# Conditioned transformer block with causal attention and gated experts

A Trainium2 kernel in raw Bass, and a series of changes to it. Each change is traced through the code, then its result is given.

The kernel computes one transformer block per batch element: a modulated norm, causal attention over 16 heads, a second modulated norm and gated experts, with residual additions. Each engine runs its own queue through `iterations`, which walks batches in a software pipeline of 16 slots, one head of `scores` and `exp` per slot, with the row maxima running eight slots ahead. Score chunks use PSUM banks 0 to 2, row maxima banks 3 and 4, the weighted sums bank 5 and all other products of the batch loop the `MISC` banks from 6 on. Extra rows of `qs` and `kz` carry the position bias, the negated row maximum and a coarse causal mask into the score product. Hand-written semaphores, counted per batch and step, order every transfer and every reuse of a buffer or bank.

## The inputs

The reference program's inputs, by name, type and shape:

~~~text
L0_attn_x: float32 [32, 512, 256]
L0_attn_w_qkv: float32 [768, 256]
L0_attn_b_qkv: float32 [768]
L0_attn_w_out: float32 [256, 256]
L0_attn_b_out: float32 [256]
L0_ffn_gate_W: float32 [8, 256]
L0_ffn_expert_W: float32 [8, 256, 256]
L0_ffn_out_W: float32 [256, 256]
L0_c: float32 [32, 256]
L0_wmod: float32 [256, 1536]
~~~

## The kernel

This version passes the check below. Parts that the changes do not touch are left out, as marked.

~~~python
from contextlib import ExitStack
import numpy as np
import concourse.bass as bass
from concourse import mybir
F32 = mybir.dt.float32
F16 = mybir.dt.float16
BF16 = mybir.dt.bfloat16
ALU = mybir.AluOpType
ACT = mybir.ActivationFunctionType
AX = mybir.AxisListType
P = 128
WS = 16.0
FS = 4 * WS * WS
QONE = 64.0
EPS = 1e-5
TOP_P = 0.3
SLOTS = 16
PE_ORDER = "01a2sbwc"
ACT_ORDER = "0s12"
DVE_ORDER = "Saboc"
LOADS = 13
TURNED_AT, ROWS_AT, SET_DVE = 17, 25, 33
SET_PE = 2
AUG = 18
STACK_DMAS = 10
def build(nc, x, w_qkv, b_qkv, w_out, b_out, gate_w, expert_w, out_w, cond, wmod,
          ident_d, mask_qk_d, kaug_d, qaug_d, out):
    NB, S, D = x.shape
    H, HD = 16, 16
    QT = S // P
    DC = D // P
    E = gate_w.shape[0]
    HP = H // 2
    assert (S, D, QT, DC) == (512, 256, 4, 2) and E == 8
    ctx = ExitStack()
    with ctx:
        def sb(name, shape, dt):
            return ctx.enter_context(nc.sbuf_tensor(name, shape, dt))
        def sem(name):
            return ctx.enter_context(nc.semaphore(name))
        def dram(name, shape, dt):
            return nc.dram_tensor(name, shape, dt, kind="Internal").ap()
        ps = ctx.enter_context(nc.psum_tensor("ps", [P, 8, 512], F32))
        ST, MX, PVB, MISC = 0, 3, 5, 6
# ... lines 45 to 119 left out
        def lend(rows, *dims):
            size = int(np.prod(dims))
            got = spare[0:rows, taken[0]:taken[0] + size]
            taken[0] += size
            if len(dims) == 2:
                got = got.rearrange("p (a b) -> p a b", a=dims[0])
            if len(dims) == 3:
                got = got.rearrange("p (a b c) -> p a b c", a=dims[0], b=dims[1])
            return got
# ... lines 129 to 142 left out
        def sm(name):
            if name not in s:
                s[name] = sem(name)
            return s[name]
# ... lines 147 to 160 left out
        def wait(eng, name, value, passed=None):
            if isinstance(value, int) and value <= 0:
                return
            eng.wait_ge(s[name], value)
            if passed and not isinstance(value, int):
                eng.sem_inc(s[passed], 1)
        SIDE = {
# ... lines 168 to 183 left out
        READ = {"ta": ("hha_ready", 2), "qk": ("qk_lo", 4), "mt": ("nm_ready", 4), "t2": ("hhc_ready", 2),
                "gate": ("gate_step", 8), "moe": ("zs_ready", 4), "v": ("v_evicted", 2), "out": ("ot_ready", 2)}
        def live(b):
            return not isinstance(b, int) or 0 <= b < NB
        def iterations(eng, one, first=-2):
            for i in range(first, 2):
                one(i)
            with eng.Fori(2, NB - 2) as i:
                one(i)
            for i in range(NB - 2, NB + 2):
                one(i)
        def side(i, t):
            for name, n, off, bank in SIDE.get(t, []):
                if live(i + off):
                    yield name, n, i + off, bank
        def before(i, t, pos, bank):
            order = [(u, q, st) for u in sorted(SIDE) for q, st in enumerate(SIDE[u])]
            at = [n for n, (u, q, _) in enumerate(order) if (u, q) == (t, pos)][0]
            for back in range(1, 3 * len(order)):
                laps, n = divmod(at - back, len(order))
                name, idx, off, bk = order[n][2]
                if bk == bank and live(i + off + laps):
                    return name, idx, i + off + laps
                if bk == bank and isinstance(i, int) and i + off + laps < 0 and laps < -1:
                    return None
            return None
        def max_at(i, t):
            return (i + 1, t - 8) if t >= 8 else (i, t + 8)
        CHUNK = [[(0, 0, 1), (1, 1, 1), (2, 2, 1), (3, 3, 1)], [(0, 1, 3), (2, 3, 1)], [(1, 2, 2)]]
        PCOL = {0: 4 * P, 1: 8 * P, 2: 7 * P}
        MPART = [[3], [2, 0], [1]]
        @block.sync
        def _(sp):
            n = [0]
            def ld(dst, src, **kw):
                sp.dma_start(dst, src, **kw).then_inc(s["ld_w"], 16)
                n[0] += 1
            ld(ident[:], ident_d)
            ld(wq_nat, w_qkv.rearrange("(k p) d -> p k d", p=P))
            ld(wo_nat, w_out.rearrange("(k p) d -> p k d", p=P))
            ld(ow_nat, out_w.rearrange("(k p) d -> p k d", p=P))
            for e in range(2):
                ld(ex_nat[:, e], expert_w[e].rearrange("(k p) d -> p k d", p=P))
            ld(g_nat, gate_w)
            ld(c_nat, cond)
            ld(wm_nat, wmod.rearrange("(k p) n -> p k n", p=P))
            ld(m_nat, mask_qk_d)
            ld(b_raw, b_qkv[0:2 * D].rearrange("(c p) -> p c", p=P), allow_slow_non_contiguous=True)
            ld(bv[:], b_qkv[2 * D:3 * D].rearrange("(c p) -> p c", p=P), allow_slow_non_contiguous=True)
            ld(bo_bc, b_out.rearrange("(o d) -> o d", o=1).broadcast_to([NB, D]))
            assert n[0] == LOADS, n[0]
            sp.wait_ge(s["set_ready"], 2)
            sp.dma_start(kz[0:AUG, :, :], kaug_d).then_inc(s["kaug_loaded"], 16)
            sp.dma_start(qs[0:AUG, :, :], qaug_d).then_inc(s["kaug_loaded"], 16)
            wait(sp, "set_dve", ROWS_AT, "passed_sp")
            sp.dma_start(rows_d, mrow).then_inc(s["rows_stored"], 16)
            sp.wait_ge(s["rows_stored"], 16)
            sp.wait_ge(s["kaug_loaded"], 32)
            wait(sp, "set_dve", SET_DVE, "passed_sp")
            wait(sp, "set_pe", SET_PE, "passed_sp")
            wait(sp, "set_ready", 2, "passed_sp")
            def load_a(b):
                wait(sp, "xna_ready", b * QT, "passed_sp")
                sp.dma_start(xa[:], x[b].rearrange("(t p) d -> p t d", p=P)).then_inc(s["xa_loaded"], 16)
                wait(sp, "hha_ready", b * 2, "passed_sp")
                sp.dma_start(mod_a[:], modT[:, b, 0:4]).then_inc(s["moda_loaded"], 16)
            def store_qk(b, n):
                wait(sp, "qk_lo", b * 4 + n + 1, "passed_sp")
                for g in (n // 2 * 2, n // 2 * 2 + 1):
                    wait(sp, f"stack_loaded{g}", b * STACK_DMAS * 16, "passed_sp")
                sp.dma_start(qk_d[n % 2, n // 2].rearrange("l p t -> p l t"), qk_st[:, n % 2]).then_inc(
                    s[f"qk_stored{n}"], 16)
            def load_stack(b, g):
                c, at = g // 2, 64 * (g % 2)
                wait(sp, f"qk_stored{2 * c}", (b + 1) * 16, "passed_sp")
                wait(sp, f"qk_stored{2 * c + 1}", (b + 1) * 16, "passed_sp")
                wait(sp, "st_ready", b * 48 - 48 + 12 * (g + 1), "passed_sp")
                done = s[f"stack_loaded{g}"]
                pr = slice(2 * g, 2 * g + 2)
                sp.dma_start(qs[1:3, pr, :], zrow[:].rearrange("p (a t) -> p a t", a=2)).then_inc(done, 16)
                for r, part in enumerate((0, 0, 1)):
                    sp.dma_start(qs[32 * (r + 1):32 * (r + 2), pr, :],
# ... lines 266 to 272 left out
            def store_negm(b, g):
                wait(sp, "nm_ready", b * 4 + g + 1, "passed_sp")
                wait(sp, "aug_loaded", (b * 4 + g) * 16, "passed_sp")
                sp.dma_start(negm_d[g], negm[:]).then_inc(s["nm_stored"], 16)
            def load_aug(b, g):
                wait(sp, "nm_stored", (b * 4 + g + 1) * 16, "passed_sp")
                sp.dma_start(qs[1:3, 2 * g:2 * g + 2, :],
                             negm_d[g].rearrange("(a j t) c -> j a (t c)", a=2, j=2)).then_inc(s["aug_loaded"], 16)
            def store_ou(b, g):
                wait(sp, "ou_ready", b * 4 + g + 1, "passed_sp")
                wait(sp, "oc_loaded", b * 32, "passed_sp")
                wait(sp, "zc_loaded", b * 16, "passed_sp")
                sp.dma_start(ou_d[P * g:P * (g + 1), :], ou[:, g, :]).then_inc(s["ou_stored"], 16)
            def load_o(b):
                wait(sp, "ou_stored", (b + 1) * 64, "passed_sp")
                wait(sp, "zr_ready", b, "passed_sp")
                sp.dma_start(zc[:], ou_d.rearrange("(h r) (u t) -> h r u t", r=32, u=4)[:, 16]).then_inc(
                    s["zc_loaded"], 16)
                wait(sp, "om_ready", b, "passed_sp")
                for c in range(DC):
                    src = ou_d.rearrange("(c h r) t -> c h r t", c=DC, r=32)[c, :, 0:HD, :]
                    sp.dma_start(oc[:, c, :], src).then_inc(s["oc_loaded"], 16)
            def store_rz(b):
                wait(sp, "zr_ready", b + 1, "passed_sp")
                wait(sp, "rz_loaded", b * 32, "passed_sp")
                sp.dma_start(rz_d.rearrange("h (u t) -> (h u) t", u=4), zr[:]).then_inc(s["rz_stored"], 16)
            def load_rz(b):
                wait(sp, "rz_stored", (b + 1) * 16, "passed_sp")
                for c in range(DC):
                    src = rz_d[8 * c:8 * c + 8, :].rearrange("h (o t) -> h o t", o=1).broadcast_to([8, HD, S])
                    sp.dma_start(rz[:, c, :], src).then_inc(s["rz_loaded"], 16)
            def load_c(b):
                wait(sp, "xg_ready", b, "passed_sp")
                sp.dma_start(xc[:], x[b].rearrange("(t p) d -> p t d", p=P)).then_inc(s["xc_loaded"], 16)
            def load_ga(b):
                wait(sp, "ot_ready", b * 2, "passed_sp")
                src = rows_d[bass.ds(b, 1), 0:2 * D].rearrange("o (k d) -> o k d", k=2).broadcast_to([P, 2, D])
                sp.dma_start(ga_bc[:], src).then_inc(s["ga_loaded"], 16)
            def load_gb(b):
                wait(sp, "zg_ready", b * 2, "passed_sp")
                sp.dma_start(gb_bc[:], rows_d[bass.ds(b, 1), 2 * D:3 * D].broadcast_to([P, D])).then_inc(
                    s["gb_loaded"], 16)
            def load_modc(b):
                wait(sp, "hhc_ready", b * 2, "passed_sp")
                sp.dma_start(mod_c[:], modT[:, b, 4:8]).then_inc(s["modc_loaded"], 16)
            def store_res(b):
                wait(sp, "res_ready", (b + 1) * 2, "passed_sp")
                sp.dma_start(out[b].rearrange("(t p) d -> p t d", p=P), res[:]).then_inc(s["res_stored"], 16)
            SP = {
# ... lines 322 to 336 left out
            def one(i):
                for t in range(SLOTS):
                    for f, n, off in SP.get(t, []):
                        if live(i + off):
                            f(*([i + off] if n is None else [i + off, n]))
            iterations(sp, one)
            wait(sp, "res_stored", NB * 16, "passed_sp")
        @block.tensor
        def _(pe):
            mm = nc.tensor.matmul
            pe.wait_ge(s["ld_w"], LOADS * 16)
            def turn(n, src, rows=P):
                return nc.tensor.transpose(ps[:, n // 4, (n % 4) * P:(n % 4) * P + rows], src, ident[0:rows, 0:rows])
            for c in range(DC):
                for k in range(6):
                    turn(c * 6 + k, wq_nat[:, k, c * P:(c + 1) * P])
                for k in range(DC):
                    turn(12 + c * 2 + k, wo_nat[:, k, c * P:(c + 1) * P])
                    turn(16 + c * 2 + k, ow_nat[:, k, c * P:(c + 1) * P])
            pe.wait_ge(s["set_act"], 1)
            pe.wait_ge(s["set_dve"], 4)
            for c in range(DC):
                turn(20 + c, g_nat[:, c * P:(c + 1) * P], E)
                x_ = turn(22 + c, c_silu[:, c * P:(c + 1) * P], NB)
            x_.then_inc(s["set_pe"], 1)
            pe.wait_ge(s["set_dve"], TURNED_AT)
            for c in range(DC):
                for e in range(2):
# ... lines 365 to 367 left out
            for n, part in enumerate((1, 0, 4, 3)):
                for c in range(DC):
                    for k in range(DC):
                        col = part * D + c * P
                        mm(ps[:, 0, (2 * n + c) * NB:(2 * n + c + 1) * NB], wm_nat[:, k, col:col + P],
                           c_silu_t[:, k, :], start=(k == 0), stop=(k == DC - 1))
            for n, part in enumerate((2, 5)):
                for k in range(DC):
                    x_ = mm(ps[0:NB, 1, n * D:(n + 1) * D], c_silu_t[:, k, :],
                            wm_nat[:, k, part * D:(part + 1) * D], start=(k == 0), stop=(k == DC - 1))
            x_.then_inc(s["set_pe"], 1)
            pe.wait_ge(s["set_dve"], SET_DVE)
            pe.wait_ge(s["set_ready"], 2)
            pe.wait_ge(s["kaug_loaded"], 32)
            def products(dst, pairs, last_sem=None):
                for n, (a, b) in enumerate(pairs):
                    x_ = mm(dst, a, b, start=(n == 0), stop=(n == len(pairs) - 1))
                return x_
            def side_step(name, n, b, bank, prev):
                if prev is not None:
                    pname, pn, pb = prev
                    rd, per = READ[pname]
                    wait(pe, rd, pb * per + (2 if pname == "gate" else pn + 1))
                dst = ps[:, MISC + bank, :]
                if name == "ta":
                    wait(pe, "xna_ready", (b + 1) * QT)
                    for t in range(QT):
                        x_ = nc.tensor.transpose(dst[:, t * P:(t + 1) * P], xn_a[:, t, n * P:(n + 1) * P], ident[:])
                    x_.then_inc(s["ta_ready"], 1)
                elif name == "t2":
                    wait(pe, "xnc_ready", (b + 1) * QT)
                    for t in range(QT):
                        x_ = nc.tensor.transpose(dst[:, t * P:(t + 1) * P], xn_c[:, t, n * P:(n + 1) * P], ident[:])
                    x_.then_inc(s["t2_ready"], 1)
                elif name == "qk":
                    wait(pe, "hla_ready", (b + 1) * 2)
                    col = (n % 2) * D + (n // 2) * P
                    w = slice(col, col + P)
# ... lines 406 to 419 left out
                elif name == "mt":
                    wait(pe, "mx_read", b * 48 + 12 * (n + 1))
                    nc.tensor.transpose(dst[0:16, 0:P], mxt[:, n, :], ident[:]).then_inc(s["mt_ready"], 1)
                elif name == "out":
                    wait(pe, "ol_ready", (b + 1) * 2)
                    for u in range(2):
                        t = slice((2 * n + u) * P, (2 * n + u + 1) * P)
# ... lines 427 to 442 left out
                elif name == "moe":
# ... lines 444 to 448 left out
                    products(dst, pairs).then_inc(s["moe_ready"], 1)
            def scores(b, h, n):
                if h % 4 == 0 and n == 0:
                    wait(pe, "aug_loaded", (b * 4 + h // 4 + 1) * 16)
                wait(pe, "exp_done", b * 48 + 3 * h + n - 2)
                col = 0
                for kt, qt, w in CHUNK[n]:
                    x_ = mm(ps[:, ST + n, col:col + w * P], kz[:, h, kt * P:(kt + 1) * P],
                            qs[:, h // 2, qt * P:(qt + w) * P], start=True, stop=True)
                    col += w * P
                x_.then_inc(s["st_ready"], 1)
            def row_scores(b, h, n):
                if h % 4 == 0 and n == 0:
                    wait(pe, f"stack_loaded{h // 4}", (b + 1) * STACK_DMAS * 16)
                wait(pe, "mx_read", b * 48 + 3 * h + n - 1)
                bank = MX + (3 * h + n) % 2
                col = 0
                for qt in MPART[n]:
                    w = (qt + 1) * P
                    mm(ps[:, bank, col:col + w], qs[:, h // 2, qt * P:(qt + 1) * P], kz[:, h, 0:w],
                       start=True, stop=False)
                    x_ = mm(ps[:, bank, col + w - P:col + w], identb[:], mask_qk[:], start=False, stop=True)
                    col += w
                x_.then_inc(s["mx_ready"], 1)
            def weigh(b, g, kt):
                if kt == 0:
                    wait(pe, "exp_done", b * 48 + 12 * (g + 1))
                    wait(pe, "masked", b * 16 + 4 * (g + 1))
                    wait(pe, "va_ready", b * 4 + g + 1)
                    wait(pe, "ou_ready", b * 4 + g)
                for j in range(4):
                    h = 4 * g + j
                    x_ = mm(ps[32 * j:32 * j + 32, PVB, kt * P:(kt + 1) * P], va[:, kt, h, :],
                            prob[:, h % 8, kt * P:(kt + 1) * P], start=(kt == 0), stop=(kt == QT - 1))
                if kt < QT - 1:
                    for j in range(4):
                        h = 4 * g + j
                        w = (QT - 1 - kt) * P
                        x_ = mm(ps[32 * j:32 * j + 32, PVB, (kt + 1) * P:S], va[:, kt, h, :],
                                prob[:, h % 8, PCOL[kt]:PCOL[kt] + w], start=False, stop=False)
                x_.then_inc(s["pv_done"], 1)
            def one(i):
                for t in range(SLOTS):
                    bm, hm = max_at(i, t)
                    bp = i if t >= 4 else i - 1
                    for what in PE_ORDER:
                        if what in "012" and live(i):
                            scores(i, t, int(what))
                        if what in "abc" and live(bm):
                            row_scores(bm, hm, "abc".index(what))
                        if what == "s":
                            for pos, (name, n, off, bank) in enumerate(SIDE.get(t, [])):
                                if live(i + off):
                                    side_step(name, n, i + off, bank, before(i, t, pos, bank))
                        if what == "w" and live(bp):
                            weigh(bp, (t // 4 - 1) % 4, t % 4)
            iterations(pe, one)
        @block.scalar
        def _(act):
            act.wait_ge(s["ld_w"], LOADS * 16)
            nc.scalar.activation(c_exp, c_nat, ACT.Exp, scale=-1.0).then_inc(s["set_act"], 1)
            wait(act, "set_dve", SET_DVE)
            wait(act, "set_ready", 2)
            wait(act, "rows_stored", 16)
            def exp(b, h, n):
                if n == 0 and h % 4 == 0:
                    wait(act, "pv_done", b * 16 + h - 4)
                wait(act, "st_ready", b * 48 + 3 * h + n + 1)
                at, w = [(0, 512), (512, 512), (1024, 256)][n]
                nc.scalar.activation(prob[:, h % 8, at:at + w], ps[:, ST + n, 0:w], ACT.Exp,
                                     scale=1.0 / FS).then_inc(s["exp_done"], 1)
            def turned(b, n, bank, ready, mod, loaded, hf, hh, hf_sem, hh_sem, hl_sem, users):
                wait(act, ready, b * 2 + n + 1)
                wait(act, loaded, (b + 1) * 16)
                wait(act, hl_sem, b * 2)
                for name, per in users:
                    wait(act, name, b * per)
                src = ps[:, MISC + bank, :]
                nc.scalar.activation(hf[:, n, :], src, ACT.Identity, bias=mod[:, 2 + n:3 + n],
                                     scale=mod[:, n:n + 1]).then_inc(s[hf_sem], 1)
                nc.scalar.activation(hh[:, n, :], src, ACT.Identity, bias=mod[:, 2 + n:3 + n],
                                     scale=mod[:, n:n + 1]).then_inc(s[hh_sem], 1)
            def side_step(name, n, b, bank):
                src = ps[:, MISC + bank, :]
                if name == "ta":
                    turned(b, n, bank, "ta_ready", mod_a, "moda_loaded", hf_a, hh_a, "hfa_ready", "hha_ready",
                           "hla_ready", [("v_ready", 2), ("qk_ready", 4)])
                elif name == "t2":
                    turned(b, n, bank, "t2_ready", mod_c, "modc_loaded", hf_c, hh_c, "hfc_ready", "hhc_ready",
                           "hlc_ready", [("moe_ready", 4)])
                elif name == "qk":
                    wait(act, "qk_ready", b * 4 + n + 1)
                    k = n % 2
                    if n >= 2:
                        wait(act, f"qk_stored{n - 2}", (b + 1) * 16)
                    else:
                        wait(act, f"qk_stored{n + 2}", b * 16)
                    nc.scalar.activation(qk_st[:, k, 0, :], src, ACT.Identity,
                                         bias=bqk[:, 2 * k + n // 2:2 * k + n // 2 + 1]).then_inc(s["qk_hi"], 1)
                elif name == "v":
                    wait(act, "v_ready", b * 2 + n + 1)
                    wait(act, "va_ready", b * 4)
                    nc.scalar.activation(vst[:, 2 * n:2 * n + 2, :], src.rearrange("p (u d) -> p u d", u=2),
                                         ACT.Copy, scale=1.0 / WS).then_inc(s["v_evicted"], 1)
                elif name == "mt":
                    wait(act, "mt_ready", b * 4 + n + 1)
                    wait(act, "nm_stored", (b * 4 + n) * 16)
                    nc.scalar.activation(negm[:], ps[0:16, MISC + bank, 0:P], ACT.Copy,
                                         scale=-1.0 / FS).then_inc(s["nm_ready"], 1)
                elif name == "moe":
                    wait(act, "moe_ready", b * 4 + n + 1)
                    wait(act, "scl_ready", b + 1)
                    wait(act, "zs_ready", b * 4)
                    nc.scalar.activation(z0[:, n, :], ps[:, MISC + bank, 0:D], ACT.Copy,
                                         scale=scl[:, 0, n:n + 1]).then_inc(s["z0_ready"], 1)
            def sums_out(b, g):
                wait(act, "pv_done", b * 16 + 4 * g + 4)
                if g == 0:
                    wait(act, "ou_stored", b * 64)
                nc.scalar.activation(ou[:, g, :], ps[:, PVB, :], ACT.Copy).then_inc(s["ou_ready"], 1)
            def gate_exp(b):
                wait(act, "gate_step", b * 8 + 2)
                wait(act, "gate_step", b * 8)
                nc.scalar.activation(gexp[:], gsub[:], ACT.Exp, scale=1.0 / WS).then_inc(s["gate_exp"], 1)
            def o_hi(b):
                wait(act, "om_ready", b + 1)
                wait(act, "out_ready", b * 2)
                wait(act, "ol_ready", b * 2)
                for c in range(DC):
                    nc.scalar.activation(oh[:, c, :], om[:, c, :], ACT.Identity,
                                         bias=bv[:, c:c + 1]).then_inc(s["oh_ready"], 1)
            def one(i):
                for t in range(SLOTS):
                    if t % 4 == 0:
                        bp = i if t >= 8 else i - 1
                        if live(bp):
                            sums_out(bp, (t // 4 - 2) % 4)
                    for what in ACT_ORDER:
                        if what in "012" and live(i):
                            exp(i, t, int(what))
                        if what == "s":
                            for name, n, b, bank in side(i, t):
                                side_step(name, n, b, bank)
                        if what == "S":
                            for name, n, b, bank in side(*((i, t - 1) if t else (i - 1, SLOTS - 1))):
                                side_step(name, n, b, bank)
                    if t == 6 and live(i - 2):
                        gate_exp(i - 2)
                    if t == 10 and live(i - 1):
                        o_hi(i - 1)
            iterations(act, one)
        @block.vector
        def _(dve):
            v = nc.vector
            k = [0]
            def step(ins):
                k[0] += 1
                ins.then_inc(s["set_dve"], 1)
                dve.wait_ge(s["set_dve"], k[0])
# ... lines 608 to 614 left out
            def split(hi, lo, src):
                step(v.tensor_scalar(hi, src, WS, None, ALU.mult))
                step(v.scalar_tensor_tensor(lo, src, WS, hi, ALU.mult, ALU.subtract))
# ... lines 618 to 634 left out
            step(v.tensor_scalar(g_abs, g_abs, 0.25, None, ALU.max))
            step(v.tensor_tensor(g_abs, g_abs, g_sgn, ALU.mult))
            step(v.tensor_scalar(mrow[:, 0:D], g_abs[:, 0:D], 1.0 / WS, None, ALU.mult))
            step(v.tensor_tensor(mrow[:, D:2 * D], g_abs[:, 0:D], bo_bc, ALU.mult))
            step(v.tensor_copy(mrow[:, 2 * D:3 * D], g_abs[:, D:2 * D]))
            assert k[0] == ROWS_AT, k[0]
            for n in range(4):
                src = ps[:, 0, 2 * n * NB:2 * (n + 1) * NB].rearrange("p (c b) -> p c b", c=2)
                step(v.tensor_scalar(modT[:, :, 2 * n:2 * n + 2].rearrange("p b c -> p c b"), src, 1.0 if n % 2 == 0 else 0.0, None, ALU.add))
            for c in range(DC):
                split(moe_hi[:, c, :], moe_lo[:, c, :], ps[:, 6 + c, :])
            assert k[0] == SET_DVE, k[0]
            dve.wait_ge(s["set_ready"], 2)
            dve.wait_ge(s["rows_stored"], 16)
            def stats(b, xt, st, mv, ve, nm, loaded, names, norm, rs):
                wait(dve, *loaded)
                wait(dve, norm, b * QT)
                s_st, s_ag, s_rdy = names
                for t in range(QT):
                    v.bn_stats(st[:, t, :], xt[:, t, :]).then_inc(s[s_st], 1)
                wait(dve, s_st, (b + 1) * QT, "passed_dve")
                for t in range(QT):
                    v.bn_aggr(mv[:, t, :], st[:, t, :]).then_inc(s[s_ag], 1)
                wait(dve, s_ag, (b + 1) * QT)
                wait(dve, rs, b)
                v.tensor_scalar(ve[:], mv[:, :, 1], EPS, None, ALU.add).then_inc(s[s_rdy], 1)
                v.tensor_scalar(nm[:], mv[:, :, 0], -1.0, None, ALU.mult).then_inc(s[s_rdy], 1)
            def lo_part(b, n, hf_sem, hh_sem, hl_sem, hf, hh, hl, users):
                wait(dve, hh_sem, b * 2 + n + 1)
                for name, per in users:
                    wait(dve, name, b * per)
                v.tensor_tensor(hl[:, n, :], hf[:, n, :], hh[:, n, :], ALU.subtract).then_inc(s[hl_sem], 1)
            def side_step(name, n, b, bank):
                src = ps[:, MISC + bank, :]
                if name == "ta":
                    lo_part(b, n, "hfa_ready", "hha_ready", "hla_ready", hf_a, hh_a, hl_a,
                            [("v_ready", 2), ("qk_ready", 4)])
                elif name == "t2":
                    lo_part(b, n, "hfc_ready", "hhc_ready", "hlc_ready", hf_c, hh_c, hl_c, [("moe_ready", 4)])
                elif name == "qk":
                    wait(dve, "qk_hi", b * 4 + n + 1)
                    kk = n % 2
                    v.scalar_tensor_tensor(qk_st[:, kk, 1, :], src, bqk[:, 2 * kk + n // 2:2 * kk + n // 2 + 1],
                                           qk_st[:, kk, 0, :], ALU.add, ALU.subtract).then_inc(s["qk_lo"], 1)
                elif name == "out":
                    wait(dve, "out_ready", b * 2 + n + 1)
                    wait(dve, "ga_loaded", (b + 1) * 16)
                    wait(dve, "x1_ready", b * 2)
                    v.tensor_tensor(ot[:, 2 * n:2 * n + 2, :], src.rearrange("p (u d) -> p u d", u=2),
                                    ga_bc[:, 0:1, :].broadcast_to([P, 2, D]), ALU.mult).then_inc(s["ot_ready"], 1)
                elif name == "gate":
                    gates(b, src)
                elif name == "moe":
                    wait(dve, "z0_ready", b * 4 + n + 1)
                    wait(dve, "zg_ready", b * 2)
                    v.scalar_tensor_tensor(zs[:, n, :], ps[:, MISC + bank, D:2 * D], scl[:, 1, n:n + 1], z0[:, n, :],
                                           ALU.mult, ALU.add).then_inc(s["zs_ready"], 1)
            def gates(b, src):
                N = 8
                def did(m):
                    wait(dve, "gate_step", b * N + m)
                lg = src[:, 0:QT * E].rearrange("p (t e) -> p t e", t=QT)
                def bc(a):
                    return a[:].rearrange("p (t o) -> p t o", o=1).broadcast_to([P, QT, E])
# ... lines 699 to 718 left out
                v.scalar_tensor_tensor(scl[:, 1, :], gcnt[:], 1.0 / WS, gp[:, :, 1], ALU.mult,
                                       ALU.mult).then_inc(s["scl_ready"], 1)
            def maxima(b, h, n):
                g, j = h // 4, h % 4
                if n == 0 and j == 0:
                    wait(dve, "mt_ready", b * 4 + g - 3)
                wait(dve, "mx_ready", b * 48 + 3 * h + n + 1)
                bank = MX + (3 * h + n) % 2
                col = 0
                for qt in MPART[n]:
                    w = (qt + 1) * P
                    x_ = v.tensor_reduce(mxt[:, g, 4 * j + qt:4 * j + qt + 1], ps[:, bank, col:col + w], AX.X, ALU.max)
                    col += w
                x_.then_inc(s["mx_read"], 1)
            def invert(b):
                wait(dve, "zc_loaded", (b + 1) * 16)
                wait(dve, "rz_stored", b * 16)
                v.reciprocal(zr[:], zc[:]).then_inc(s["zr_ready"], 1)
            def normalise(b):
                wait(dve, "oc_loaded", (b + 1) * 32)
                wait(dve, "rz_loaded", (b + 1) * 32)
                wait(dve, "ol_ready", b * 2)
                v.tensor_tensor(om[:], oc[:], rz[:], ALU.mult).then_inc(s["om_ready"], 1)
            def o_lo(b):
                wait(dve, "oh_ready", b * 2 + 2)
                wait(dve, "out_ready", b * 2)
                for c in range(DC):
                    v.scalar_tensor_tensor(ol[:, c, :], om[:, c, :], bv[:, c:c + 1], oh[:, c, :], ALU.add,
                                           ALU.subtract).then_inc(s["ol_ready"], 1)
            def other(i, t):
                if t == 1 and live(i - 2):
                    stats(i - 2, x1, st_c, mv_c, ve_c, nm_c, ("x1_ready", (i - 2 + 1) * 2),
                          ("lnc_stats", "lnc_aggr", "lnc_ready"), "xnc_ready", "rsc_ready")
                if t == 12 and live(i + 2):
                    stats(i + 2, xa, st_a, mv_a, ve_a, nm_a, ("xa_loaded", (i + 2 + 1) * 16),
                          ("lna_stats", "lna_aggr", "lna_ready"), "xna_ready", "rsa_ready")
                if t == 7 and live(i - 1):
                    invert(i - 1)
                if t == 10 and live(i - 1):
                    normalise(i - 1)
                if t == 11 and live(i - 1):
                    o_lo(i - 1)
            def one(i):
                for t in range(SLOTS):
                    bm, hm = max_at(i, t)
                    for what in DVE_ORDER:
                        if what in "abc" and live(bm):
                            maxima(bm, hm, "abc".index(what))
                        if what == "s":
                            for name, n, b, bank in side(i, t):
                                side_step(name, n, b, bank)
                        if what == "S":
                            for name, n, b, bank in side(*((i, t - 1) if t else (i - 1, SLOTS - 1))):
                                side_step(name, n, b, bank)
                        if what == "o":
                            other(i, t)
            iterations(dve, one)
        @block.gpsimd
        def _(pool):
            q = nc.gpsimd
            q.memset(kz[:], 0.0).then_inc(s["set_ready"], 1)
            q.memset(qs[:], 0.0)
            q.memset(va[:], 1.0)
            q.memset(neg_half[:], -0.5)
            q.memset(zrow[:], 0.0).then_inc(s["set_ready"], 1)
            pool.wait_ge(s["set_ready"], 2)
            pool.wait_ge(s["rows_stored"], 16)
            wait(pool, "set_dve", SET_DVE, "passed_pool")
            wait(pool, "set_pe", SET_PE, "passed_pool")
            def norm(b, xt, xn, ve, nm, rs, ready, rs_sem, xn_sem, turned_sem):
                wait(pool, ready, (b + 1) * 2, "passed_pool")
                q.tensor_tensor(rs[:], ve[:], neg_half[:], ALU.pow).then_inc(s[rs_sem], 1)
                wait(pool, rs_sem, b + 1, "passed_pool")
                wait(pool, turned_sem, b * 2, "passed_pool")
                for t in range(QT):
                    q.tensor_scalar(xn[:, t, :], xt[:, t, :], nm[:, t:t + 1], rs[:, t:t + 1], ALU.add,
                                    ALU.mult).then_inc(s[xn_sem], 1)
            def spread(b, g):
                wait(pool, "v_evicted", (b + 1) * 2, "passed_pool")
                wait(pool, "pv_done", b * 16 - 4 * (3 - g), "passed_pool")
                q.tensor_scalar(va[:, :, 4 * g:4 * g + 4, 0:HD],
                                vst[:, :, 64 * g:64 * g + 64].rearrange("p t (h d) -> p t h d", h=4),
                                1.0, 0.0, ALU.mult, ALU.add).then_inc(s["va_ready"], 1)
            def add_bias(b):
                wait(pool, "xc_loaded", (b + 1) * 16, "passed_pool")
                wait(pool, "ga_loaded", (b + 1) * 16, "passed_pool")
                wait(pool, "x1_ready", b * 2, "passed_pool")
                q.tensor_tensor(xg[:], xc[:], ga_bc[:, 1:2, :].broadcast_to([P, QT, D]), ALU.add).then_inc(s["xg_ready"], 1)
            def residual(b, n):
                wait(pool, "ot_ready", b * 2 + n + 1, "passed_pool")
                wait(pool, "xg_ready", b + 1, "passed_pool")
                wait(pool, "lnc_stats", b * QT, "passed_pool")
                wait(pool, "xnc_ready", b * QT, "passed_pool")
                wait(pool, "res_ready", b * 2, "passed_pool")
                q.tensor_tensor(x1[:, 2 * n:2 * n + 2, :], ot[:, 2 * n:2 * n + 2, :], xg[:, 2 * n:2 * n + 2, :],
                                ALU.add).then_inc(s["x1_ready"], 1)
            def finish(b, n):
                wait(pool, "zs_ready", b * 4 + 2 * n + 2, "passed_pool")
                wait(pool, "gb_loaded", (b + 1) * 16, "passed_pool")
                wait(pool, "res_ready", b * 2, "passed_pool")
                t = slice(2 * n, 2 * n + 2)
                q.tensor_tensor(zg[:, t, :], zs[:, t, :], gb_bc[:].rearrange("p (o d) -> p o d", o=1).broadcast_to([P, 2, D]),
                                ALU.mult).then_inc(s["zg_ready"], 1)
                wait(pool, "zg_ready", b * 2 + n + 1, "passed_pool")
                wait(pool, "res_stored", b * 16, "passed_pool")
                q.tensor_tensor(res[:, t, :], zg[:, t, :], x1[:, t, :], ALU.add).then_inc(s["res_ready"], 1)
            def mask(b, h):
                wait(pool, "exp_done", b * 48 + 3 * h + 1, "passed_pool")
                d = prob[:, h % 8, 0:4 * P].rearrange("p (a t) -> p a t", a=4)
                q.affine_select(out=d, in_=d, compare_op=ALU.is_ge, fill=0.0, base=0, pattern=[[0, 4], [1, P]],
                                channel_multiplier=-1).then_inc(s["masked"], 1)
            def one(i):
                for t in range(SLOTS):
                    if live(i):
                        mask(i, t)
                    if t == 1 and live(i - 2):
                        norm(i - 2, x1, xn_c, ve_c, nm_c, rs_c, "lnc_ready", "rsc_ready", "xnc_ready", "t2_ready")
                    if t == 0 and live(i):
                        for g in range(3):
                            spread(i, g)
                    if t == 4 and live(i):
                        spread(i, 3)
                    if t == 5 and live(i - 1):
                        add_bias(i - 1)
                    if t == 11 and live(i - 2):
                        finish(i - 2, 0)
                    if t == 12 and live(i + 2):
                        norm(i + 2, xa, xn_a, ve_a, nm_a, rs_a, "lna_ready", "rsa_ready", "xna_ready", "ta_ready")
                    if t == 13 and live(i - 2):
                        finish(i - 2, 1)
                    if t == 15 and live(i - 1):
                        residual(i - 1, 0)
                        residual(i - 1, 1)
            iterations(pool, one)
_INS = ["L0_attn_x", "L0_attn_w_qkv", "L0_attn_b_qkv", "L0_attn_w_out", "L0_attn_b_out", "L0_ffn_gate_W",
        "L0_ffn_expert_W", "L0_ffn_out_W", "L0_c", "L0_wmod"]
def constants():
    at = np.arange(P)
    qk = np.where(at[None, :] > at[:, None], -1e30, 0.0).astype(np.float32)
    kaug = np.zeros((AUG, 16, 512), np.float16)
    kaug[0] = np.arange(512) * (FS / QONE)
    kaug[1, 0::2] = FS
    kaug[2, 1::2] = FS
    qaug = np.zeros((AUG, 8, 512), np.float16)
    qaug[0] = QONE
    for r in range(1, AUG - 2):
        kaug[2 + r, :, 32 * r:32 * r + 32] = FS
        qaug[2 + r, :, 0:32 * r] = -60000.0
    return {"ident": np.eye(P, dtype=np.float32), "mask_qk": qk, "kaug": kaug, "qaug": qaug}
def kernel(**inputs):
    import concourse.bacc as bacc
    from concourse.bass_utils import run_bass_kernel_spmd
    nc = bacc.Bacc("TRN2", target_bir_lowering=False, num_devices=1)
    arrays = {name: np.ascontiguousarray(inputs[name]) for name in _INS}
    arrays.update(constants())
    args = [nc.dram_tensor(f"in_{name}", a.shape, mybir.dt.from_np(a.dtype), kind="ExternalInput").ap()
            for name, a in arrays.items()]
    shape = arrays["L0_attn_x"].shape
    out = nc.dram_tensor("out_0", shape, F32, kind="ExternalOutput").ap()
    build(nc, *args, out)
    r = run_bass_kernel_spmd(nc, [{f"in_{name}": a for name, a in arrays.items()}], core_ids=[0])
    return r.results[0]["out_0"]
~~~

## The check

Each version is built for the chip and then run in the instruction-level simulator with its race detector on. The run must end, and the outputs must be finite and agree with the reference within bounds. A version can fail by a data race (a PSUM bank conflict among them), a semaphore race, a deadlock, NaN or inf, wrong values, a read of memory that it has not written, or a refusal by the build. The simulator fills memory that was never written with NaN and refuses most reads of bytes that still belong to an earlier tile.

## Change 1, to the kernel above

~~~diff
--- before.py
+++ after.py
@@ -583,15 +583,12 @@
                         bp = i if t >= 8 else i - 1
                         if live(bp):
                             sums_out(bp, (t // 4 - 2) % 4)
-                    for what in ACT_ORDER:
-                        if what in "012" and live(i):
-                            exp(i, t, int(what))
-                        if what == "s":
-                            for name, n, b, bank in side(i, t):
-                                side_step(name, n, b, bank)
-                        if what == "S":
-                            for name, n, b, bank in side(*((i, t - 1) if t else (i - 1, SLOTS - 1))):
-                                side_step(name, n, b, bank)
+                    if live(i):
+                        exp(i, t, 0)
+                        exp(i, t, 1)
+                        exp(i, t, 2)
+                    for name, n, b, bank in side(i, t):
+                        side_step(name, n, b, bank)
                     if t == 6 and live(i - 2):
                         gate_exp(i - 2)
                     if t == 10 and live(i - 1):
~~~

The scalar engine's `one` drops the loop over `ACT_ORDER` and issues `exp` 0, 1 and 2 and then the slot's `side_step` calls, where `side_step` formerly followed `exp` 0. Two things are to be checked: whether `scores(i, t, 2)` can raise `st_ready` without waiting on that slot's scalar `side_step`, and whether the vector engine's `side_step` waits on `qk_hi`, `hha_ready` and `z0_ready` close no cycle.

`PE_ORDER` is `"01a2sbwc"`, so `scores(i, t, 2)` is issued ahead of the slot's tensor `side_step`. Its wait, `b * 48 + 3 * h + n - 2`, is 48i + 3t, the count that `exp(i, t - 1, 2)` completes. Each scalar branch waits for `ta_ready`, `t2_ready`, `qk_ready`, `v_ready`, `mt_ready` or `moe_ready` of this slot's tensor step. The Trainium skill (TensorE: Matmul & The Clock Gate) states that matmuls complete in program order. A scalar `side_step` therefore could never finish before `scores(i, t, 2)`, and `exp` 1 and 2 wait on `st_ready` alone.

`DVE_ORDER` is `"Saboc"`, so the vector engine takes slot t's `side_step` in slot t + 1, waiting on `qk_hi`, `hha_ready`, `hhc_ready` or `z0_ready` where it follows a scalar step. The scalar engine now raises these after `exp` 2. Through `row_scores` with n = 0, that `exp` needs `mx_read` at 48bm + 3hm - 1, from slot t - 1's second `maxima`, which the vector queue has already passed.

`exp` reads banks 0 to 2 and writes `prob`; `side_step` reads `MISC` banks. No shared bytes change order and no circle closes.

Verdict: it passes the check.

Result: the version passed the check.

## Change 2, to the kernel above

This one passes the check and is taken as given; a later change starts from it.

~~~diff
--- before.py
+++ after.py
@@ -15,9 +15,9 @@
 EPS = 1e-5
 TOP_P = 0.3
 SLOTS = 16
-PE_ORDER = "01a2sbwc"
-ACT_ORDER = "0s12"
-DVE_ORDER = "Saboc"
+PE_ORDER = "01a2bswc"
+ACT_ORDER = "012s"
+DVE_ORDER = "absoc"
 LOADS = 13
 TURNED_AT, ROWS_AT, SET_DVE = 17, 25, 33
 SET_PE = 2
@@ -489,19 +489,25 @@
                 x_.then_inc(s["pv_done"], 1)
             def one(i):
                 for t in range(SLOTS):
+                    here = live(i)
                     bm, hm = max_at(i, t)
+                    if here:
+                        scores(i, t, 0)
+                        scores(i, t, 1)
+                    if live(bm):
+                        row_scores(bm, hm, 0)
+                    if here:
+                        scores(i, t, 2)
+                    if live(bm):
+                        row_scores(bm, hm, 1)
+                    for pos, (name, n, off, bank) in enumerate(SIDE.get(t, [])):
+                        if live(i + off):
+                            side_step(name, n, i + off, bank, before(i, t, pos, bank))
                     bp = i if t >= 4 else i - 1
-                    for what in PE_ORDER:
-                        if what in "012" and live(i):
-                            scores(i, t, int(what))
-                        if what in "abc" and live(bm):
-                            row_scores(bm, hm, "abc".index(what))
-                        if what == "s":
-                            for pos, (name, n, off, bank) in enumerate(SIDE.get(t, [])):
-                                if live(i + off):
-                                    side_step(name, n, i + off, bank, before(i, t, pos, bank))
-                        if what == "w" and live(bp):
-                            weigh(bp, (t // 4 - 1) % 4, t % 4)
+                    if live(bp):
+                        weigh(bp, (t // 4 - 1) % 4, t % 4)
+                    if live(bm):
+                        row_scores(bm, hm, 2)
             iterations(pe, one)
         @block.scalar
         def _(act):
~~~

## Change 3, on top of change 2

This one passes the check and is taken as given; later changes start from it.

~~~diff
--- before.py
+++ after.py
@@ -589,15 +589,12 @@
                         bp = i if t >= 8 else i - 1
                         if live(bp):
                             sums_out(bp, (t // 4 - 2) % 4)
-                    for what in ACT_ORDER:
-                        if what in "012" and live(i):
-                            exp(i, t, int(what))
-                        if what == "s":
-                            for name, n, b, bank in side(i, t):
-                                side_step(name, n, b, bank)
-                        if what == "S":
-                            for name, n, b, bank in side(*((i, t - 1) if t else (i - 1, SLOTS - 1))):
-                                side_step(name, n, b, bank)
+                    if live(i):
+                        exp(i, t, 0)
+                        exp(i, t, 1)
+                        exp(i, t, 2)
+                    for name, n, b, bank in side(i, t):
+                        side_step(name, n, b, bank)
                     if t == 6 and live(i - 2):
                         gate_exp(i - 2)
                     if t == 10 and live(i - 1):
@@ -751,33 +748,28 @@
                 for c in range(DC):
                     v.scalar_tensor_tensor(ol[:, c, :], om[:, c, :], bv[:, c:c + 1], oh[:, c, :], ALU.add,
                                            ALU.subtract).then_inc(s["ol_ready"], 1)
-            def other(i, t):
-                if t == 1 and live(i - 2):
-                    stats(i - 2, x1, st_c, mv_c, ve_c, nm_c, ("x1_ready", (i - 2 + 1) * 2),
-                          ("lnc_stats", "lnc_aggr", "lnc_ready"), "xnc_ready", "rsc_ready")
-                if t == 12 and live(i + 2):
-                    stats(i + 2, xa, st_a, mv_a, ve_a, nm_a, ("xa_loaded", (i + 2 + 1) * 16),
-                          ("lna_stats", "lna_aggr", "lna_ready"), "xna_ready", "rsa_ready")
-                if t == 7 and live(i - 1):
-                    invert(i - 1)
-                if t == 10 and live(i - 1):
-                    normalise(i - 1)
-                if t == 11 and live(i - 1):
-                    o_lo(i - 1)
             def one(i):
                 for t in range(SLOTS):
                     bm, hm = max_at(i, t)
-                    for what in DVE_ORDER:
-                        if what in "abc" and live(bm):
-                            maxima(bm, hm, "abc".index(what))
-                        if what == "s":
-                            for name, n, b, bank in side(i, t):
-                                side_step(name, n, b, bank)
-                        if what == "S":
-                            for name, n, b, bank in side(*((i, t - 1) if t else (i - 1, SLOTS - 1))):
-                                side_step(name, n, b, bank)
-                        if what == "o":
-                            other(i, t)
+                    if live(bm):
+                        maxima(bm, hm, 0)
+                        maxima(bm, hm, 1)
+                    for name, n, b, bank in side(i, t):
+                        side_step(name, n, b, bank)
+                    if t == 1 and live(i - 2):
+                        stats(i - 2, x1, st_c, mv_c, ve_c, nm_c, ("x1_ready", (i - 2 + 1) * 2),
+                              ("lnc_stats", "lnc_aggr", "lnc_ready"), "xnc_ready", "rsc_ready")
+                    if t == 12 and live(i + 2):
+                        stats(i + 2, xa, st_a, mv_a, ve_a, nm_a, ("xa_loaded", (i + 2 + 1) * 16),
+                              ("lna_stats", "lna_aggr", "lna_ready"), "xna_ready", "rsa_ready")
+                    if t == 7 and live(i - 1):
+                        invert(i - 1)
+                    if t == 10 and live(i - 1):
+                        normalise(i - 1)
+                    if t == 11 and live(i - 1):
+                        o_lo(i - 1)
+                    if live(bm):
+                        maxima(bm, hm, 2)
             iterations(dve, one)
         @block.gpsimd
         def _(pool):
~~~

## Change 4, on top of change 3

~~~diff
--- before.py
+++ after.py
@@ -15,16 +15,12 @@
 EPS = 1e-5
 TOP_P = 0.3
 SLOTS = 16
-PE_ORDER = "01a2bswc"
-ACT_ORDER = "012s"
-DVE_ORDER = "absoc"
 LOADS = 13
 TURNED_AT, ROWS_AT, SET_DVE = 17, 25, 33
 SET_PE = 2
-AUG = 18
 STACK_DMAS = 10
 def build(nc, x, w_qkv, b_qkv, w_out, b_out, gate_w, expert_w, out_w, cond, wmod,
-          ident_d, mask_qk_d, kaug_d, qaug_d, out):
+          ident_d, mask_qk_d, kaug_d, out):
     NB, S, D = x.shape
     H, HD = 16, 16
     QT = S // P
@@ -232,16 +228,15 @@
             ld(bv[:], b_qkv[2 * D:3 * D].rearrange("(c p) -> p c", p=P), allow_slow_non_contiguous=True)
             ld(bo_bc, b_out.rearrange("(o d) -> o d", o=1).broadcast_to([NB, D]))
             assert n[0] == LOADS, n[0]
-            sp.wait_ge(s["set_ready"], 2)
-            sp.dma_start(kz[0:AUG, :, :], kaug_d).then_inc(s["kaug_loaded"], 16)
-            sp.dma_start(qs[0:AUG, :, :], qaug_d).then_inc(s["kaug_loaded"], 16)
+            sp.wait_ge(s["set_ready"], 3)
+            sp.dma_start(kz[0:3, :, :], kaug_d).then_inc(s["kaug_loaded"], 16)
             wait(sp, "set_dve", ROWS_AT, "passed_sp")
             sp.dma_start(rows_d, mrow).then_inc(s["rows_stored"], 16)
             sp.wait_ge(s["rows_stored"], 16)
-            sp.wait_ge(s["kaug_loaded"], 32)
+            sp.wait_ge(s["kaug_loaded"], 16)
             wait(sp, "set_dve", SET_DVE, "passed_sp")
             wait(sp, "set_pe", SET_PE, "passed_sp")
-            wait(sp, "set_ready", 2, "passed_sp")
+            wait(sp, "set_ready", 3, "passed_sp")
             def load_a(b):
                 wait(sp, "xna_ready", b * QT, "passed_sp")
                 sp.dma_start(xa[:], x[b].rearrange("(t p) d -> p t d", p=P)).then_inc(s["xa_loaded"], 16)
@@ -377,8 +372,8 @@
                             wm_nat[:, k, part * D:(part + 1) * D], start=(k == 0), stop=(k == DC - 1))
             x_.then_inc(s["set_pe"], 1)
             pe.wait_ge(s["set_dve"], SET_DVE)
-            pe.wait_ge(s["set_ready"], 2)
-            pe.wait_ge(s["kaug_loaded"], 32)
+            pe.wait_ge(s["set_ready"], 3)
+            pe.wait_ge(s["kaug_loaded"], 16)
             def products(dst, pairs, last_sem=None):
                 for n, (a, b) in enumerate(pairs):
                     x_ = mm(dst, a, b, start=(n == 0), stop=(n == len(pairs) - 1))
@@ -514,7 +509,7 @@
             act.wait_ge(s["ld_w"], LOADS * 16)
             nc.scalar.activation(c_exp, c_nat, ACT.Exp, scale=-1.0).then_inc(s["set_act"], 1)
             wait(act, "set_dve", SET_DVE)
-            wait(act, "set_ready", 2)
+            wait(act, "set_ready", 3)
             wait(act, "rows_stored", 16)
             def exp(b, h, n):
                 if n == 0 and h % 4 == 0:
@@ -647,7 +642,7 @@
             for c in range(DC):
                 split(moe_hi[:, c, :], moe_lo[:, c, :], ps[:, 6 + c, :])
             assert k[0] == SET_DVE, k[0]
-            dve.wait_ge(s["set_ready"], 2)
+            dve.wait_ge(s["set_ready"], 3)
             dve.wait_ge(s["rows_stored"], 16)
             def stats(b, xt, st, mv, ve, nm, loaded, names, norm, rs):
                 wait(dve, *loaded)
@@ -780,6 +775,8 @@
             q.memset(neg_half[:], -0.5)
             q.memset(zrow[:], 0.0).then_inc(s["set_ready"], 1)
             pool.wait_ge(s["set_ready"], 2)
+            q.memset(qs[0:1, :, :], QONE).then_inc(s["set_ready"], 1)
+            pool.wait_ge(s["set_ready"], 3)
             pool.wait_ge(s["rows_stored"], 16)
             wait(pool, "set_dve", SET_DVE, "passed_pool")
             wait(pool, "set_pe", SET_PE, "passed_pool")
@@ -853,16 +850,11 @@
 def constants():
     at = np.arange(P)
     qk = np.where(at[None, :] > at[:, None], -1e30, 0.0).astype(np.float32)
-    kaug = np.zeros((AUG, 16, 512), np.float16)
-    kaug[0] = np.arange(512) * (FS / QONE)
-    kaug[1, 0::2] = FS
-    kaug[2, 1::2] = FS
-    qaug = np.zeros((AUG, 8, 512), np.float16)
-    qaug[0] = QONE
-    for r in range(1, AUG - 2):
-        kaug[2 + r, :, 32 * r:32 * r + 32] = FS
-        qaug[2 + r, :, 0:32 * r] = -60000.0
-    return {"ident": np.eye(P, dtype=np.float32), "mask_qk": qk, "kaug": kaug, "qaug": qaug}
+    aug = np.zeros((3, 16, 512), np.float16)
+    aug[0] = np.arange(512) * (FS / QONE)
+    aug[1, 0::2] = FS
+    aug[2, 1::2] = FS
+    return {"ident": np.eye(P, dtype=np.float32), "mask_qk": qk, "kaug": aug}
 def kernel(**inputs):
     import concourse.bacc as bacc
     from concourse.bass_utils import run_bass_kernel_spmd
~~~

The `qaug_d` input and the augmentation rows beyond the first three are removed, and a further Pool memset sets `qs[0:1]` to `QONE`, with the `set_ready` and `kaug_loaded` waits adjusted. Two things are to be checked: whether `prob` above the diagonal is harmless through `exp`, `mask` and `weigh` without those rows, and whether every user of `qs` and `kz` is ordered after their initial writes.

Row 0 of `kz` holds 16k and row 0 of `qs` holds 64, and `exp` scales by 1/1024, so key k adds k to the exponent. The maximum subtracted through `negm` covers only keys up to q, because `row_scores` adds `mask_qk`. The removed rows 3 to 17 added -60000 wherever the key lay in a later block of 32, leaving k - q at most 31 above the diagonal.

Now chunk 0 of `CHUNK` holds full 128 by 128 diagonal blocks, with k - q up to 127. The Trainium skill (ScalarE: Activation LUTs) gives fp32 compute, whose limit is near e^88.7. With equal content terms, 780 pairs per block, 3,120 of the 65,536 in bank `ST`, become inf in `exp`. `mask` would fill them with 0.0 before `weigh`, which waits on `masked`, so the check's ban on inf is broken where a chip's output would not be harmed.

At the second place, `set_ready` reaches 3 with the new memset. Sync waits for 3 before loading `kz[0:3]`, and the tensor engine waits for 3 and for `kaug_loaded` 16. That order holds; `exp` alone fails.

Verdict: it produces NaN or inf.

Result: the version produced NaN or inf.

~~~text
NonfiniteError: dt.float32@ps_set:[[4096, 128], [1, 512]]_acted has 2961 nonfinite elements, 4.51812744140625%
~~~

## Change 5, on top of change 3

~~~diff
--- before.py
+++ after.py
@@ -15,9 +15,6 @@
 EPS = 1e-5
 TOP_P = 0.3
 SLOTS = 16
-PE_ORDER = "01a2bswc"
-ACT_ORDER = "012s"
-DVE_ORDER = "absoc"
 LOADS = 13
 TURNED_AT, ROWS_AT, SET_DVE = 17, 25, 33
 SET_PE = 2
@@ -780,6 +777,8 @@
             q.memset(neg_half[:], -0.5)
             q.memset(zrow[:], 0.0).then_inc(s["set_ready"], 1)
             pool.wait_ge(s["set_ready"], 2)
+            q.memset(qs[0:1, :, :], QONE).then_inc(s["set_ready"], 1)
+            pool.wait_ge(s["set_ready"], 3)
             pool.wait_ge(s["rows_stored"], 16)
             wait(pool, "set_dve", SET_DVE, "passed_pool")
             wait(pool, "set_pe", SET_PE, "passed_pool")
~~~

The three unused order strings are deleted, and Pool gains a memset of `qs[0:1]` to `QONE` that raises `set_ready` a third time, followed by a Pool wait for 3. Two things are to be checked: whether that memset and the `qaug_d` DMA into `qs[0:AUG]` are ordered against each other, and whether the tensor engine's reads of `qs` are ordered after the memset.

The Pool queue raises `set_ready` to 1 with `q.memset(kz[:], 0.0)` and to 2 with `q.memset(zrow[:], 0.0)`. It then passes `pool.wait_ge(s["set_ready"], 2)` and issues `q.memset(qs[0:1, :, :], QONE)`. On the sync queue, `sp.wait_ge(s["set_ready"], 2)` is the last wait before `sp.dma_start(qs[0:AUG, :, :], qaug_d)`. One increment thus releases both writers. The memset covers partition 0 and the DMA partitions 0 to 17; the Pool's wait for 3 holds back only the Pool.

Two writes to partition 0 of `qs` are therefore unordered, which is a data race. Row 0 of `qaug` is also `QONE`, so either order leaves 64.0 and a chip would not be harmed; the race detector's rule is broken.

The tensor engine's own wait is for 2, yet its reads are covered. `row_scores` waits on `stack_loaded`, which follows `qk_lo`, and the tensor `qk` step waits on `hla_ready`. That leads back through `hha_ready` and `ta_ready` to `xna_ready`, raised by `norm` after `pool.wait_ge(s["set_ready"], 3)`. The pair of writes is the fault.

Verdict: it fails with a data race.

Result: the version failed with a data race.

~~~text
RaceCondition: Single-core race (core 0)
WRITE(qs) without proper synchronization with prior op WRITE(qs) which is Pool instruction #10, but this WRITE is only synchronized with Pool instructions through #9. The current op is SDMA packets on HWDGE queue of SP (qSPDynamicHW) engines 0,1,2,3,4,5,6,7,8 (#14 on engine 0).
Prior Instruction I-6913 :  PL Memset wait:S[set_ready]>=2 out=[dt.float16@qs_set:[[4096, 1], [1, 4096]]] mode=Const constant=21504  update:S[set_ready]++1
Current Instruction I-67 :  SP DMACopy out=[dt.float16@qs_set:[[4096, 18], [1, 4096]]] in=[dt.float16@in_qaug_set:[[4096, 18], [1, 4096]]] queue=qSPDynamicHW mode=Copy oob_is_err=True cce_op=AluOpType.bypass single_packet=False ant_dge_precooked=True  update:S[kaug_loaded]+=16
~~~

## Change 6, on top of change 3

~~~diff
--- before.py
+++ after.py
@@ -15,9 +15,6 @@
 EPS = 1e-5
 TOP_P = 0.3
 SLOTS = 16
-PE_ORDER = "01a2bswc"
-ACT_ORDER = "012s"
-DVE_ORDER = "absoc"
 LOADS = 13
 TURNED_AT, ROWS_AT, SET_DVE = 17, 25, 33
 SET_PE = 2
@@ -238,10 +235,10 @@
             wait(sp, "set_dve", ROWS_AT, "passed_sp")
             sp.dma_start(rows_d, mrow).then_inc(s["rows_stored"], 16)
             sp.wait_ge(s["rows_stored"], 16)
-            sp.wait_ge(s["kaug_loaded"], 32)
+            sp.wait_ge(s["kaug_loaded"], 16)
             wait(sp, "set_dve", SET_DVE, "passed_sp")
             wait(sp, "set_pe", SET_PE, "passed_sp")
-            wait(sp, "set_ready", 2, "passed_sp")
+            wait(sp, "set_ready", 3, "passed_sp")
             def load_a(b):
                 wait(sp, "xna_ready", b * QT, "passed_sp")
                 sp.dma_start(xa[:], x[b].rearrange("(t p) d -> p t d", p=P)).then_inc(s["xa_loaded"], 16)
~~~

The three unused order strings are deleted, and on the sync queue the `kaug_loaded` wait goes from 32 to 16 and the later `set_ready` wait from 2 to 3. Two things are to be checked: whether the increments of `set_ready` reach 3, and whether the `kaug_d` and `qaug_d` DMAs have both landed before later sync DMAs write `qs` or `kz`.

The Pool queue raises `set_ready` with `q.memset(kz[:], 0.0)` and with `q.memset(zrow[:], 0.0)`, one each, so the count ends at 2. `wait(sp, "set_ready", 3, "passed_sp")` would park the sync queue for good, before any `load_a`, and the vector `stats` would starve on `xa_loaded`. That is a second fault: the `kaug_loaded` wait stands three lines above it and is met first.

The DMAs into `kz[0:AUG]` and `qs[0:AUG]` each add 16 to `kaug_loaded`, with no wait between them, for a total of 32. The Trainium skill (DMA: Bandwidth & Descriptors) says that a DMA from this queue runs on the largest k up to 16 that divides its slowest dimensions, and that 16 - k is added at once. For 18 partitions k is 9, so 7 + 7 = 14 arrives immediately and two of the eighteen shares complete 16.

`sp.wait_ge(s["kaug_loaded"], 16)` can thus pass on either DMA or on a mix, and proves neither table landed. `load_stack`, which writes `qs[1:3]` inside the `qaug_d` rows, gets no cover from it. The wait is a semaphore race.

Verdict: it fails with a semaphore race.

Result: the version failed with a semaphore race.

~~~text
SemaphoreRace: SP (I-73) waits for semaphore $106 kaug_loaded >= 16, which can be met by SP (I-66) (incremented it to 16) and also by SP (I-67) (incremented it to 32): on hardware the wait may pass after either.
~~~
